# Graph attention layer with layer norms, residuals and a feed-forward block

A Trainium2 kernel in raw Bass, and a series of changes to it. Each change is traced through the code, then its result is given.

For each pair of edge chunks, gpsimd gathers node rows into a ring of buffers. The vector and scalar engines normalise them, and the tensor engine transposes and projects them in PSUM to form messages. A second loop reloads the messages, weights them by the softmax coefficients, and sums them per destination with matmuls against equality masks; the scalar engine builds these masks from transposed destination lines in `ps_f`. A node loop then adds the residuals and applies the feed-forward block. Each engine runs its own instruction stream, and only explicit semaphores, with `wait_count` skipping counts of zero or less, order the engines against each other.

## The inputs

The reference program's inputs, by name, type and shape:

~~~text
x: float32 [50000, 256]
src: int32 [12500]
dst: int32 [12500]
edge_type_2: int32 [12500]
edge_weight: float32 [12500]
L0_gnn_W_src: float32 [256, 256]
L0_gnn_W_dst: float32 [256, 256]
L0_gnn_att_src: float32 [2, 8, 32]
L0_gnn_att_dst: float32 [2, 8, 32]
L0_gnn_bias: float32 [256]
L0_gnn_ln1_g: float32 [256]
L0_gnn_ln1_b: float32 [256]
L0_gnn_ln2_g: float32 [256]
L0_gnn_ln2_b: float32 [256]
L0_gnn_ffn_W1: float32 [1024, 256]
L0_gnn_ffn_b1: float32 [1024]
L0_gnn_ffn_W2: float32 [256, 1024]
L0_gnn_ffn_b2: float32 [256]
~~~

## The kernel

This version passes the check below. Parts that the changes do not touch are left out, as marked.

~~~python
from contextlib import ExitStack
import numpy as np
import concourse.bass as bass
from concourse import mybir
F32 = mybir.dt.float32
F32R = mybir.dt.float32r
I32 = mybir.dt.int32
ALU = mybir.AluOpType
ACT = mybir.ActivationFunctionType
AX = mybir.AxisListType.X
P = 128
TG = 4
GR = TG * P
HEADS = 8
BLOCKS = P // HEADS
EPS = 1e-5
BIG = 1e30
NODES = 50000
class Step:
    def __init__(self, k, off, turn=2):
        self.k, self.off, self.turn = k, off, turn
    def __add__(self, d):
        return Step(self.k, self.off + d, self.turn)
    def __sub__(self, d):
        return Step(self.k, self.off - d, self.turn)
    @property
    def n(self):
        return self.turn * self.k + self.off
    def before(self, bufs):
        return (self.turn // bufs) * self.k + self.off // bufs
    @property
    def half(self):
        return self.before(2)
    @property
    def par(self):
        return self.off % 2
    def exists(self, count):
        return not isinstance(self.n, int) or 0 <= self.n < count
def chunks(j):
    return [Step(j.k, 2 * j.off + q, 2 * j.turn) for q in range(2)]
def wait_count(eng, sem, count):
    if not (isinstance(count, int) and count <= 0):
        eng.wait_ge(sem, count)
AB = 4
LAG = 2
XB = 8
XK = 4
RB = 4
MB = 4
SB = 20
SBN = 6
RO = 4
ENDS_KEPT = 4
SPLITS = 9
NB = 4
TURN_AT = (1, 8)
RSTD_AT = (14, 26, 78)
STATS2_AT = 12
RELU2_AT = 26
def steps(eng, body, first, last, lo, hi, turn=2):
    for s in range(first, lo):
        body(Step(0, s, turn))
    if hi > lo:
        with eng.Fori(lo // turn, hi // turn) as k:
            for s in range(turn):
                body(Step(k, s, turn))
    for s in range(max(lo, hi), last):
        body(Step(0, s, turn))
def build(nc, x, ends_cols, next_cols, type_cols, weight_cols, dst_line, w_src_t, w_dst_t,
          att_src, att_dst, bias, g1, b1, g2, b2, g1_cols, b1_cols, w1_t, ffn_b1_cols, w2_t, ffn_b2, out):
    NROWS, D = x.shape
    NT = NODES // P + 1
    NG = (NT + TG - 1) // TG
    NR = NT * P
    NCH = next_cols.shape[1]
    EP = NCH * P
    BW = EP // BLOCKS
    NPAIR = NCH // 2
    C = D // HEADS
    KC = D // P
    F = w1_t.shape[1]
    MF = F // P
    SC = 2 * HEADS
    WV = D + 2 * SC
    EMPTY = EP
    SQ = 32
    QS = P // SQ
    NQ = GR // SQ
    assert NB == XK and (XB - XK) * TG * D == 2 * AB * GR and (NPAIR - NB) % XB > XK and NPAIR % XB == 1
    assert D == KC * P and NODES < NR <= NROWS and NCH % 2 == 0 and NCH < P and EP % BLOCKS == 0 and NPAIR > RELU2_AT and NCH > RSTD_AT[2] and D == 2 * P and QS * KC * SQ == D
    sums = nc.dram_tensor("sums", (EP + P, D), F32, kind="Internal").ap()
    row_of = [nc.dram_tensor(f"row_of_{i}", (NROWS + P, 1), I32, kind="Internal").ap() for i in range(RB)]
    msgs = nc.dram_tensor("msgs", (EP, D), F32, kind="Internal").ap()
    line = nc.dram_tensor("line", (EP + 2, 1), I32, kind="Internal").ap()
    s_src = nc.dram_tensor("s_src", (EP, 1), I32, kind="Internal").ap()
    s_type = nc.dram_tensor("s_type", (EP, 1), I32, kind="Internal").ap()
    s_weight = nc.dram_tensor("s_weight", (EP, 1), I32, kind="Internal").ap()
    h_rows = [nc.dram_tensor(f"h_rows_{i}", (GR, D), F32, kind="Internal").ap() for i in range(2)]
    z_rows = [nc.dram_tensor(f"z_rows_{i}", (GR, D), F32, kind="Internal").ap() for i in range(2)]
# ... lines 100 to 102 left out
    with ExitStack() as ctx:
        def sb(name, shape, dt=F32):
            return ctx.enter_context(nc.sbuf_tensor(name, shape, dt))
        def sem(name):
            return ctx.enter_context(nc.semaphore(name))
# ... lines 108 to 110 left out
        ffn2 = [sb(f"ffn2_{n}", [P, MF, D], F32R) for n in ("hi", "lo")]
        ident = sb("ident", [P, P])
        ones, eps, unread = (sb(name, [P, 1]) for name in ("ones", "eps", "unread"))
        rows = sb("rows", [P, 6, D])
        hidden_bias = sb("hidden_bias", [P, MF])
        minus_half = sb("minus_half", [P, 2 * TG])
        node_rows = sb("node_rows", [P, NT], I32)
        xt = [sb(f"xt_{n}", [P, KC, GR], F32R) for n in ("hi", "lo")]
        zt = [sb(f"zt_{n}", [P, 2, KC, GR], F32R) for n in ("hi", "lo")]
        with nc.sbuf_tensor("xb_early", [P, XB - XK, TG, D], F32) as xb_early:
            pass
        act_hi = sb("act_hi", [P, AB, GR], F32R)
        act_lo = sb("act_lo", [P, AB, GR], F32R)
        xb = sb("xb", [P, XK, TG, D])
        h = sb("h", [P, 2, TG, D])
        stat = sb("stat", [P, TG, 6])
        mv = sb("mv", [P, 4, TG, 2])
        newton = sb("newton", [P, 4, TG])
        root = sb("root", [P, 4, TG])
        rstd = sb("rstd", [P, 4, TG])
        shift = sb("shift", [P, 4, TG])
        n_stat, n_mv = sb("n_stat", [P, TG, 6]), sb("n_mv", [P, TG, 2])
        n_var, n_mm = sb("n_var", [P, 2, TG]), sb("n_mm", [P, 2, TG])
        n_rstd, n_shift = sb("n_rstd", [P, 2, TG]), sb("n_shift", [P, 2, TG])
        ARENA = 23552
        arena = sb("arena", [P, ARENA])
        used = [0]
        def part(dims, dt=None):
            n = int(np.prod(dims))
            a = arena[:, used[0]:used[0] + n]
# ... lines 141 to 224 left out
        def pb(name):
            return ctx.enter_context(nc.psum_tensor(name, [P, 2, 512], F32))
# ... lines 227 to 251 left out
        def sem_pair(name):
            return [sem(f"{name}_{i}") for i in range(2)]
        rec_in, stored = (sem_pair(n) for n in ("rec_in", "stored"))
        msg_stored = [sem(f"msg_stored_{i}") for i in range(MB)]
        agg_stored = [sem(f"agg_stored_{i}") for i in range(RO)]
        x_in = [sem(f"x_in_{i}") for i in range(NB)]
        rows_stored = [sem(f"rows_stored_{i}") for i in range(RB)]
        gathered = [sem(f"gathered_{i}") for i in range(XB)]
        msg_loaded = [sem(f"msg_loaded_{i}") for i in range(SB // 2)]
        def gather_buf(f):
            b = f.off % XB
            return xb[:, b, :, :] if b < XK else xb_early[:, b - XK, :, :]
        def wide(a, dims):
            return a.to_broadcast(dims)
        def records_stored(eng):
            for i in range(RO):
                eng.wait_ge(agg_stored[i], 16 * ((NPAIR + RO - 1 - i) // RO))
        def loaded(j):
            b = j.off % SB
            return msg_soon[:, 2 * b:2 * b + 2, :] if b < SBN else msg_late[:, 2 * (b - SBN):2 * (b - SBN) + 2, :]
        def load_ends(eng, c):
            to = 2 * (NPAIR - ENDS_KEPT)
            eng.dma_start(fix_ends[c:to:2, :, :], sums[0:EP].rearrange("(j p c) d -> c j p d", p=P, c=2)[c][0:NPAIR - ENDS_KEPT, 0:P:P - 1, :]).then_inc(fix_in, 16)
        def by_quarter(a):
            return a.rearrange("p (q b f) -> p q b f", q=QS, b=KC)
        def by_half(a):
            return a.rearrange("p (b q f) -> p q b f", q=QS, b=KC)
        def acc(i):
            return ps_a if i.par == 0 else ps_t
        def tiles(g):
            return min(TG, NT - TG * g.n)
        def node_buf(g):
            return (g.off + NPAIR) % NB
        def front_stats(eng, f):
            wait_count(eng, x_stats, TG * f.n)
            for t in range(TG):
                eng.bn_stats(stat[:, t, :], gather_buf(f)[:, t, :]).then_inc(stat_step, 1)
            eng.wait_ge(stat_step, TG * f.n + TG)
            eng.sem_inc(dve_gate, 1)
            for t in range(TG):
                eng.bn_aggr(mv[:, f.off % 4, t, :], stat[:, t, :]).then_inc(x_stats, 1)
        def front_slots(q):
            return min(2, NPAIR - 2 * q), slice(2 * (q % 2), 2 * (q % 2) + min(2, NPAIR - 2 * q))
        def front_root(eng, q):
            pairs, at = front_slots(q)
            eng.wait_ge(x_stats, TG * (2 * q + pairs))
            eng.activation(root[:, at, :], mv[:, at, :, 1], ACT.Sqrt, bias=eps[:, :], scale=1.0).then_inc(x_root, 1)
        def front_rstd(eng, q):
            pairs, at = front_slots(q)
            eng.wait_ge(x_root, q + 1)
            wait_count(eng, h_ready, TG * (2 * q - 2))
            eng.reciprocal(root[:, at, :], root[:, at, :]).then_inc(x_pow, 1)
            eng.wait_ge(x_pow, 3 * q + 1)
            eng.scalar_tensor_tensor(out=rstd[:, at, :], in0=root[:, at, :], scalar=-0.5, in1=root[:, at, :],
# ... lines 306 to 308 left out
                                     op0=ALU.add, op1=ALU.mult).then_inc(x_pow, 1)
            eng.wait_ge(x_pow, 3 * q + 3)
            eng.scalar_tensor_tensor(out=rstd[:, at, :], in0=newton[:, at, :], scalar=1.5, in1=root[:, at, :],
                                     op0=ALU.add, op1=ALU.mult).then_inc(x_rstd, 1)
            eng.wait_ge(x_rstd, q + 1)
            eng.scalar_tensor_tensor(out=shift[:, at, :], in0=mv[:, at, :, 0], scalar=-1.0, in1=rstd[:, at, :],
                                     op0=ALU.mult, op1=ALU.mult).then_inc(x_scaled, 1)
        def front_relu(eng, f):
            eng.wait_ge(x_scaled, f.n // 2 + 1)
            wait_count(eng, xt_turned, KC * (f.n - 1))
            for t in range(TG):
                eng.activation(h[:, f.par, t, :], gather_buf(f)[:, t, :], ACT.Relu,
                               bias=shift[:, f.off % 4, t:t + 1], scale=rstd[:, f.off % 4, t:t + 1]).then_inc(h_ready, 1)
        def front_turn(eng, f):
            eng.wait_ge(h_ready, TG * f.n + TG)
            wait_count(eng, xt_lo, KC * f.n)
            for k in range(KC):
                for t in range(TG):
                    ins = eng.transpose(ps_t[:, k, t * P:(t + 1) * P], h[:, f.par, t, k * P:(k + 1) * P],
                                        ident[:, :])
                ins.then_inc(xt_turned, 1)
        def front_hi(eng, f):
            wait_count(eng, xs_done, TG * (f.n - 1))
            for k in range(KC):
                eng.wait_ge(xt_turned, KC * f.n + k + 1)
                eng.copy(zt[0][:, f.par, k, :], ps_t[:, k, :]).then_inc(xt_hi, 1)
        def front_lo(eng, f):
            wait_count(eng, xs_done, TG * (f.n - 1))
            for k in range(KC):
                eng.wait_ge(xt_hi, KC * f.n + k + 1)
                eng.tensor_tensor(zt[1][:, f.par, k, :], ps_t[:, k, :], zt[0][:, f.par, k, :].bitcast(F32),
                                  ALU.subtract).then_inc(xt_lo, 1)
        def front_project(eng, f, t, c1):
            if t == 0:
                eng.wait_ge(xt_lo, KC * f.n + KC)
            if t < 2:
                wait_count(eng, xs_out, 2 * (f.n - 1) + 1)
                to = ps_x[:, t, 0:c1]
            else:
                wait_count(eng, msg_made, 2 * (f.n - 2) + t - 1)
                wait_count(eng, xs_out, 2 * (f.n - 1))
                to = (ps_f if f.par == 0 else ps_a)[:, t - 2, 0:c1]
            n = 0
            for k in range(KC):
                for a, b in ((0, 0), (0, 1), (1, 0)):
                    ins = eng.matmul(to, zt[a][:, f.par, k, t * P:(t + 1) * P],
                                     proj[b][:, k, 0:c1], start=(n == 0), stop=(n == 3 * KC - 1))
                    n += 1
            ins.then_inc(xs_done, 1)
        PAIR_LOOP = (NPAIR, NPAIR, XB)
        SUM_LOOP = (NPAIR, NPAIR, SB)
        NODE_LOOP = (NG, NG, 4)
        block = ctx.enter_context(nc.Block())
        @block.sync
        def _(sp):
            sp.dma_start(edge_ends.rearrange("p c o -> p (c o)"), ends_cols).then_inc(cols_in, 16)
            sp.dma_start(next_i, next_cols).then_inc(cols_in, 16)
            sp.dma_start(type_i, type_cols).then_inc(cols_in, 16)
            sp.dma_start(ew, weight_cols).then_inc(cols_in, 16)
            sp.dma_start(line_row, dst_line).then_inc(line_in, 16)
            def quarter(q):
                return slice(SQ * q, SQ * q + SQ)
            def rows_of(a, q):
                return a.rearrange("(q b f) n -> q f b n", q=QS, b=KC)[q]
            def cols_of(a, q):
                return a.rearrange("o (q b f) -> q f (b o)", q=QS, b=KC)[q]
# ... lines 375 to 382 left out
            for n, a in enumerate((bias, g1, b1, g2, b2, ffn_b2)):
                sp.dma_start(rows[:, n, :], a.to_broadcast([P, D])).then_inc(rows_in, 16)
            sp.wait_ge(line_in, 16)
            sp.wait_ge(in_order, 1)
            sp.dma_start(line_ch[0:NCH, :], bass.AP(line.tensor, 0, [[P, NCH], [1, P + 2]])).then_inc(line_ch_in, 16)
            sp.wait_ge(empty_set, 1)
            sp.wait_ge(rows_in, 16 * (7 + 2 * QS))
            sp.dma_start(sums[EMPTY:EMPTY + P, :], rows[:, 0, :]).then_inc(empty_stored, 16)
            for i in range(RB):
                sp.dma_start(row_of[i][0:NR, :].rearrange("(p t) o -> p (t o)", p=P), node_rows[:, :]).then_inc(rows_cleared, 16)
            def load_nodes(g):
                b = node_buf(g)
                if g.n < NB:
                    sp.wait_ge(h_ready, TG * (NPAIR - NB + g.n + 1))
                wait_count(sp, nh_ready, TG * (g.n - NB + 1))
                sp.sem_inc(sp_gate, 1)
                wait_count(sp, x_res_ready, g.n - NB + 1)
                sp.dma_start(xb[:, b, 0:tiles(g), :], x_tiles[:, bass.ds(TG * g.n, tiles(g)), :]).then_inc(x_in[b], 16)
            def pair(j):
                if not j.exists(NPAIR):
                    return
                sp.wait_ge(msg_made, 2 * j.n + 2)
                sp.dma_start(msgs.rearrange("(j p c) d -> j p c d", p=P, c=2)[j.n],
                             msg_out[:, j.off % MB, :, :]).then_inc(msg_stored[j.off % MB], 16)
                g = j.n - (NPAIR - NB - 2)
                if 0 <= g < NB:
                    load_nodes(Step(0, g, 4))
            steps(sp, pair, 0, NPAIR, *PAIR_LOOP)
            def load_pair(j):
# ... lines 412 to 421 left out
                sp.dma_start(loaded(j), msgs.rearrange("(j p c) d -> j p c d", p=P, c=2)[j.n]).then_inc(msg_loaded[b // 2], 16)
            def sum_pair(j):
                load_pair(j + SB - 1)
                if not j.exists(NPAIR):
                    return
                b = 2 * (j.off % RO)
                if j.n == NPAIR - 1:
                    for k in range(NPAIR - ENDS_KEPT - RO, NPAIR - ENDS_KEPT):
                        sp.wait_ge(agg_stored[k % RO], 16 * (k // RO + 1))
                    for c in range(2):
                        load_ends(sp, c)
                sp.wait_ge(rec_made, j.n + 1)
                if j.n >= NPAIR - ENDS_KEPT:
                    for c in range(2):
                        sp.dma_start(fix_ends[2 * j.n + c:2 * j.n + c + 1, :, :], rec_out[0:P:P - 1, b + c, :]).then_inc(fix_in, 16)
                sp.dma_start(sums[0:EP].rearrange("(j p c) d -> j p c d", p=P, c=2)[j.n],
                             rec_out[:, b:b + 2, :]).then_inc(agg_stored[j.off % RO], 16)
            steps(sp, sum_pair, 1 - SB, NPAIR, *SUM_LOOP)
            def quarters(n, tile, rows_n, stored_n, landed, turned, to):
# ... lines 441 to 444 left out
                for q in range(QS):
                    sp.dma_start(to[SQ * q:SQ * q + SQ, :, :], rows_n[n % 2].rearrange("(j n) (q e) -> q n j e", n=SQ, q=QS)[q]).then_inc(landed, 16)
            def nodes(i):
                g, o, n, b = i + 4, i - 1, i + 1, i + 3
# ... lines 449 to 464 left out
        def _(pool):
            pool.memset(ident[:, :], 0.0).then_inc(consts, 1)
            pool.memset(ones[:, :], 1.0).then_inc(consts, 1)
            pool.memset(eps[:, :], EPS).then_inc(consts, 1)
# ... lines 469 to 472 left out
            pool.iota(chunk_i[:, 0:1], pattern=[[1, 1]], base=0, channel_multiplier=1).then_inc(consts, 1)
            pool.iota(chunk_i[:, 1:2], pattern=[[1, 1]], base=EP + 1, channel_multiplier=1).then_inc(consts, 1)
            pool.memset(bounds, 1.0).then_inc(consts, 1)
            pool.iota(flag_i, pattern=[[1, 1]], base=NROWS, channel_multiplier=1).then_inc(consts, 1)
            pool.wait_ge(consts, 10)
            pool.affine_select(out=ident[:, :], in_=ident[:, :], compare_op=ALU.not_equal, fill=1.0, base=0,
# ... lines 479 to 487 left out
            with pool.If(disorder > 0):
                pool.wait_ge(weights_split, 2 * KC)
                pool.dma_start(all_dst, line_row[0:1, 1:EP + 1].to_broadcast([P, EP])).then_inc(all_in, 16)
                pool.iota(all_num, pattern=[[1, BW]], base=0, channel_multiplier=0).then_inc(num_ready, 1)
                pool.wait_ge(ranked, 2)
                pool.wait_ge(all_in, 16)
                pool.wait_ge(num_ready, 1)
                with pool.Fori(0, NCH) as c:
# ... lines 496 to 499 left out
                    for to, at, n in ((s_src, 0, 2), (line, 1, 3), (s_type, 0, 4), (s_weight, 0, 5)):
                        pool.indirect_dma_start(to, bass.IndirectOffsetOnAxis(ap=moved[:, at:at + 1], axis=0),
                                                moved[:, n:n + 1], None).then_inc(sorted_out, 16)
                    pool.wait_ge(sorted_out, 64 * c + 64)
                    pool.sem_inc(pool_gate, 1)
# ... lines 505 to 507 left out
                pool.wait_ge(sorted_in, 16 * 5)
            pool.memset(flag_f, 0.0).then_inc(in_order, 1)
            def gather(j):
                if not j.exists(NPAIR):
                    return
                b = j.off % XB
                for t in range(TG):
                    wait_count(pool, h_ready, TG * (j.n - XB) + t + 1)
                    at = edge_ends[:, 2 * j.n + t % 2, 1 - t // 2:2 - t // 2]
                    pool.indirect_dma_start(gather_buf(j)[:, t, :], None, x,
                                            bass.IndirectOffsetOnAxis(ap=at, axis=0)).then_inc(gathered[b], 16)
            def place(c):
                if c.n in RSTD_AT:
                    input_rstd(Step(0, RSTD_AT.index(c.n), 4))
                b = c.off % RB
                wait_count(pool, rows_stored[b], 16 * c.before(RB))
                pool.sem_inc(pool_gate, 1)
                pool.indirect_dma_start(row_of[b], bass.IndirectOffsetOnAxis(ap=records[:, c.n, 0:1], axis=0),
                                        records[:, c.n, 1:2], None).then_inc(rows_stored[b], 16)
            def input_rstd(g):
                pool.wait_ge(n_prepared, 2 * g.n + 2)
                wait_count(pool, nh_ready, TG * (g.n - 1))
                pool.tensor_tensor(n_rstd[:, g.par, :], n_var[:, g.par, :], minus_half[:, 0:TG], ALU.pow).then_inc(n_pow, 1)
                pool.wait_ge(n_pow, g.n + 1)
                pool.tensor_tensor(n_shift[:, g.par, :], n_mm[:, g.par, :], n_rstd[:, g.par, :], ALU.mult).then_inc(n_scaled, 1)
            def pair(j):
                gather(j)
            pool.wait_ge(in_order, 1)
            steps(pool, pair, 0, NPAIR, *PAIR_LOOP)
            pool.wait_ge(target_ready, 1)
            pool.wait_ge(rows_cleared, 16 * RB)
            steps(pool, place, 0, NCH, NCH, NCH, RB)
            for i in range(RB):
                pool.wait_ge(rows_stored[i], 16 * ((NCH + RB - 1 - i) // RB))
            pool.wait_ge(rec_made, 1)
            for to, of in zip([node_rows[:, :]] + [other_rows[:, i, :] for i in range(RB - 1)], row_of):
                pool.dma_start(to, of[0:NR, :].rearrange("(p t) o -> p (t o)", p=P)).then_inc(node_rows_in, 16)
            def gather_records(g):
                wait_count(pool, rec_in[g.par], 64 * g.half)
                wait_count(pool, y_made, 2 * (g.n - 1))
                pool.sem_inc(pool_gate, 1)
                for t in range(tiles(g)):
                    at = node_rows[:, TG * g.n + t:TG * g.n + t + 1]
                    pool.indirect_dma_start(rec[:, g.par, t, :], None, sums,
                                            bass.IndirectOffsetOnAxis(ap=at, axis=0)).then_inc(rec_in[g.par], 16)
            def first_rstd(n):
                pool.wait_ge(y_prepared, 2 * n.n + 2)
                wait_count(pool, z_ready, n.n)
                pool.tensor_tensor(y_rstd, y_var, minus_half[:, 0:TG], ALU.pow).then_inc(y_pow, 1)
                pool.wait_ge(y_pow, n.n + 1)
                pool.tensor_tensor(y_shift, y_mm, y_rstd, ALU.mult).then_inc(y_scaled, 1)
            def second_rstd(o):
                pool.wait_ge(u_prepared, o.n + 1)
                pool.tensor_tensor(u_rstd, u_var, minus_half[:, 0:TG], ALU.pow).then_inc(u_scaled, 1)
            def input_residual(n):
                b = node_buf(n)
                pool.wait_ge(x_in[b], 16 * (n.before(NB) + 1))
                wait_count(pool, out_ready, n.n - NB + 1)
                pool.tensor_tensor(x_res[:, n.off % NB], xb[:, b, :, :], wide(rows[:, 4:5, :], [P, TG, D]), ALU.add).then_inc(x_res_ready, 1)
            def first_residual(n):
                pool.wait_ge(z_ready, n.n + 1)
# ... lines 569 to 577 left out
            def input_lo(a):
                pool.wait_ge(nt_hi, KC * a.n + KC)
                pool.tensor_tensor(xt[1][:, :, :], h_t, xt[0][:, :, :].bitcast(F32), ALU.subtract).then_inc(nt_lo, KC)
            def z_rest(n):
                pool.wait_ge(zt_hi, KC * n.n + KC)
                pool.tensor_tensor(zt[1][:, n.par, :, :], z_t, zt[0][:, n.par, :, :].bitcast(F32), ALU.subtract).then_inc(zt_lo, KC)
# ... lines 584 to 610 left out
            pool.wait_ge(masks_made, 1)
            pool.indirect_dma_start(sums, bass.IndirectOffsetOnAxis(ap=fix_pos[0:NCH, :], axis=0), fix_rec[0:NCH, :], None).then_inc(fix_stored, 16)
            input_residual(Step(0, 1, 4))
            pool.wait_ge(node_rows_set, RB - 1)
            pool.wait_ge(fix_stored, 16)
            for g in range(2):
# ... lines 617 to 619 left out
        def _(act):
            act.dma_start(w_src, w_src_t.rearrange("(k p) n -> p k n", p=P)).then_inc(weights_in, 16)
            act.dma_start(w_dst, w_dst_t.rearrange("(k p) n -> p k n", p=P)).then_inc(weights_in, 16)
            for n, a in enumerate((att_src[0:1], att_src[1:2], att_dst[0:1], att_dst[1:2])):
                act.dma_start(att[:, n, :], a.to_broadcast([P, D])).then_inc(weights_in, 16)
            act.wait_ge(consts, 13)
            act.wait_ge(weights_in, 16 * 6)
# ... lines 627 to 631 left out
            def ffn_hi():
                act.wait_ge(setup_step, 16 + KC + 1 + D // SQ)
                for k in range(KC):
                    act.copy(lift[0][:, k, :], w_lift[:, k, :]).then_inc(proj_hi_ready, 1)
                for k in range(KC):
                    act.copy(ffn1[0][:, k, :], w1[:, k, :]).then_inc(proj_hi_ready, 1)
                act.copy(ffn2[0][:, :, :], w2).then_inc(proj_hi_ready, 1)
            def pair(j):
                src = ps_f if j.par == 0 else ps_a
                if (j + 1).exists(NPAIR):
                    front_hi(act, j + 1)
                if (j + 3).exists(NPAIR):
                    front_relu(act, j + 3)
                if j.n % 2 == 0 and (j + 4).exists(NPAIR):
                    front_root(act, j.n // 2 + 2)
                if j.exists(NPAIR):
                    act.wait_ge(xs_done, TG * j.n + 2)
                    wait_count(act, msg_made, 2 * (j.n - 1))
                    act.copy(base[:, 2 * j.par:2 * j.par + 2, :], ps_x[:, :, 0:D])
                    act.copy(dst_sc[:, 2 * j.n:2 * j.n + 2, :], ps_x[:, :, D:WV]).then_inc(xs_out, 1)
                    act.wait_ge(xs_done, TG * j.n + TG)
                    act.copy(src_sc[:, 2 * j.n:2 * j.n + 2, :], src[:, :, D:D + SC]).then_inc(xs_out, 1)
                if j.n == 2:
                    ffn_hi()
            steps(act, pair, -4, NPAIR, *PAIR_LOOP)
            def input_relu(a):
                act.wait_ge(n_scaled, a.n + 1)
                wait_count(act, nt_turned, KC * min(a.n - 1, 2))
                wait_count(act, h_stored, 16 * (a.n - 3))
                for t in range(TG):
                    to, of = h[:, a.par, t, :], xb[:, node_buf(a), t, :]
                    act.activation(by_half(to) if a.n < 2 else to, by_quarter(of) if a.n < 2 else of, ACT.Relu,
                                   bias=n_shift[:, a.par, t:t + 1], scale=n_rstd[:, a.par, t:t + 1]).then_inc(nh_ready, 1)
            act.wait_ge(alpha_turned, 1)
            act.copy(cand[0:NCH], ps_t[0:NCH, :, :].rearrange("p k (q e) -> p (k q) e", q=4)).then_inc(alpha_copied, 1)
            for g in range(2):
                input_relu(Step(0, g, 4))
            act.wait_ge(diff_ready, 2)
            act.activation(prob[0:NCH], prob[0:NCH], ACT.Exp).then_inc(exp_ready, 1)
            act.activation(unread[:, :], ones[:, :], ACT.Gelu)
            def equals(j):
                act.wait_ge(line_turned, j.n + 1)
                wait_count(act, agg_done, j.n - 1)
                two = slice(2 * j.par, 2 * j.par + 2)
                for q in range(2):
                    act.activation(distance[:, 2 * j.par + q, :], ps_f[:, j.par, q * P:(q + 1) * P], ACT.Abs,
                                   bias=minus_dst[:, 2 * j.n + q:2 * j.n + q + 1], scale=1.0).then_inc(distance_made, 1)
                act.wait_ge(distance_made, 2 * j.n + 2)
                act.activation(eq[:, two, :], distance[:, two, :], ACT.Relu, bias=ones[:, :], scale=-1.0).then_inc(eq_ready, 1)
            def gelu(i, m):
                n = MF * i.n + m
                act.wait_ge(f_done, n + 1)
                wait_count(act, act_used, n + 1 - AB)
                act.activation(act_hi[:, m % AB, :], ps_f[:, m % 2, :], ACT.Gelu, bias=hidden_bias[:, m:m + 1]).then_inc(act_hi_ready, 1)
                act.activation(ps_f[:, m % 2, :], ps_f[:, m % 2, :], ACT.Gelu, bias=hidden_bias[:, m:m + 1]).then_inc(act_f_ready, 1)
            def input_hi(a):
                wait_count(act, lifted, TG * a.n)
# ... lines 689 to 714 left out
            def nodes(i):
# ... lines 716 to 722 left out
                for m in range(MF):
# ... lines 724 to 731 left out
                    gelu(i, m)
            def sum_pair(j):
                equals(j)
                if j.n - 1 in TURN_AT:
                    input_hi(Step(0, TURN_AT.index(j.n - 1), 4))
                if j.n == RELU2_AT:
                    input_relu(Step(0, 2, 4))
# ... lines 739 to 742 left out
        def _(dve):
            def link(ins, s, n):
                ins.then_inc(s, 1)
                dve.wait_ge(s, n)
# ... lines 747 to 762 left out
            for c0, c1, of in ((0, D, w_src), (D, WV, proj_f)):
                for k in range(KC):
                    dve.wait_ge(proj_hi_ready, k + 1 if c0 == 0 else KC + k + 1)
                    dve.tensor_tensor(proj[1][:, k, c0:c1], of[:, k, :], proj[0][:, k, c0:c1].bitcast(F32), ALU.subtract).then_inc(weights_split, 1)
            def ffn_scale():
                dve.wait_ge(rows_in, 16 * (7 + 2 * QS))
                for k in range(KC):
                    dve.tensor_scalar(w1[:, k, :], w1[:, k, :], g1_col[:, k:k + 1], None, ALU.mult).then_inc(setup_step, 1)
                dve.tensor_tensor(rows[:, 2, :], rows[:, 2, :], rows[:, 5, :], ALU.add).then_inc(setup_step, 1)
                for q in range(QS):
                    for k in range(KC):
                        p, c = slice(SQ * q, SQ * q + SQ), SQ * (KC * q + k)
                        dve.tensor_tensor(w_lift[p, k, c:c + SQ], w_lift[p, k, c:c + SQ], ident[p, p], ALU.add).then_inc(setup_step, 1)
            def ffn_lo():
                dve.wait_ge(proj_hi_ready, 4 * KC + 1)
# ... lines 778 to 835 left out
            def pair(j):
                if (j - 1).exists(NPAIR):
                    message(j - 1)
                if (j + 1).exists(NPAIR):
                    front_lo(dve, j + 1)
                if (j + 5).exists(NPAIR):
                    dve.wait_ge(gathered[(j + 5).off % XB], 64 * ((j + 5).before(XB) + 1))
                    front_stats(dve, j + 5)
                if j.n == -4:
                    dve.wait_ge(line_ch_in, 16)
                    dve.tensor_copy(line_f[0:NCH], line_ch[0:NCH]).then_inc(bounds_step, 1)
                if j.n == NPAIR - 2:
                    input_stats(Step(0, 0, 4))
                if j.n % 2 == 0 and (j + 4).exists(NPAIR):
                    front_rstd(dve, j.n // 2 + 2)
                if j.n == -4:
                    dve.wait_ge(bounds_turned, 1)
                    dve.tensor_copy(bounds, ps_x[:, 0, 0:3 * NCH].rearrange("p (a c) -> p a c", a=3)).then_inc(bounds_step, 1)
                    dve.wait_ge(hidden_in, 16 * (1 + 2 * QS))
                    dve.wait_ge(hidden_pe, 1)
                    dve.tensor_tensor(hidden_bias[:, :], hidden_bias[:, :], ps_a[:, 1, 0:MF], ALU.add).then_inc(hidden_made, 1)
                if j.n == 1:
                    ffn_scale()
                if j.n == 3:
                    ffn_lo()
                if j.n == 6:
                    masks_equal()
                if j.n == 8:
                    masks_limits()
                if j.n == 10:
                    masks_carried()
                if j.n == 12:
                    masks_fixed()
                if j.n in score_ends:
                    scores(*score_ends[j.n])
            count = [0]
            def step(ins):
                count[0] += 1
                ins.then_inc(mask_step, 1)
            def settle():
                dve.wait_ge(mask_step, count[0])
            C = slice(0, NCH)
# ... lines 878 to 952 left out
            def tick(ins):
                ticks[0] += 1
                ins.then_inc(scan_step, 1)
                dve.wait_ge(scan_step, ticks[0])
            C = slice(0, NCH)
            def scan(to, mask, of, first, op0, op1, turn=1):
                for hd in range(HEADS):
                    dve.tensor_tensor_scan(to[C, hd, ::turn], mask[C, ::turn], of[C, hd, ::turn], first, op0, op1).then_inc(scan_step, 1)
                ticks[0] += HEADS
                dve.wait_ge(scan_step, ticks[0])
# ... lines 963 to 1007 left out
            def weigh(j):
                b = j.off % SB
                dve.wait_ge(msg_loaded[b // 2], 32 * j.before(SB) + (32 if (j - j.n % 2 + 1).exists(NPAIR) else 16))
                m = loaded(j).rearrange("p c (h d) -> p c h d", h=HEADS)
                dve.tensor_tensor(m, m, alpha[:, 2 * j.n:2 * j.n + 2, :].rearrange("p c (h o) -> p c h o", o=1).to_broadcast([P, 2, HEADS, D // HEADS]),
                                  ALU.mult).then_inc(vals_ready, 1)
            def record(j):
                dve.wait_ge(agg_done, j.n + 1)
                wait_count(dve, agg_stored[j.off % RO], 16 * j.before(RO))
                dve.tensor_tensor(rec_out[:, 2 * (j.off % RO):2 * (j.off % RO) + 2, :], ps_a[:, j.par, :].rearrange("p (c d) -> p c d", c=2),
                                  wide(rows[:, 0:1, :], [P, 2, D]), ALU.add).then_inc(rec_made, 1)
            def sum_pair(j):
                if j.exists(NPAIR):
                    weigh(j)
                if (j - 1).exists(NPAIR):
                    record(j - 1)
                if j.n - 2 in TURN_AT:
                    input_lo(Step(0, TURN_AT.index(j.n - 2), 4))
                if j.n == STATS2_AT:
                    input_stats(Step(0, 2, 4))
# ... lines 1028 to 1047 left out
            def turn(n, landed, of, to, turned):
                dve.wait_ge(landed, 64 * (n + 1))
                dve.transpose(to.rearrange("p k n -> p (k n)"), of.rearrange("p j (k f) -> p k j f", k=KC)).then_inc(turned, 1)
            def turn_input(a):
                wait_count(dve, nt_lo, KC * a.n)
                turn(a.n - 2, h_quarters, hq, h_t, h_turned)
            def turn_z(n):
                wait_count(dve, zt_lo, KC * n.n)
                turn(n.n - 1, z_quarters, zq, z_t, z_turned)
            def input_lo(a):
                for k in range(KC):
                    dve.wait_ge(nt_hi, KC * a.n + k + 1)
                    dve.tensor_tensor(xt[1][:, k, :], ps_t[:, k, :], xt[0][:, k, :].bitcast(F32), ALU.subtract).then_inc(nt_lo, 1)
            def z_rest(n):
                for k in range(KC):
                    dve.wait_ge(zt_hi, KC * n.n + k + 1)
                    dve.tensor_tensor(zt[1][:, n.par, k, :], ps_t[:, k, :], zt[0][:, n.par, k, :].bitcast(F32),
                                      ALU.subtract).then_inc(zt_lo, 1)
# ... lines 1066 to 1083 left out
            def centre(o):
                for t in range(TG):
                    dve.scalar_tensor_tensor(out=u[:, t, :], in0=u[:, t, :], scalar=u_mv[:, t, 0:1], in1=rows[:, 3, :],
                                             op0=ALU.subtract, op1=ALU.mult).then_inc(out_step, 1)
# ... lines 1088 to 1096 left out
            def act_rest(i, m):
                n = MF * i.n + m
                dve.wait_ge(act_f_ready, n + 1)
                wait_count(dve, act_used, n + 1 - AB)
                dve.tensor_tensor(act_lo[:, m % AB, :], ps_f[:, m % 2, :], act_hi[:, m % AB, :].bitcast(F32),
                                  ALU.subtract).then_inc(act_lo_ready, 1)
# ... lines 1103 to 1144 left out
            steps(dve, sum_pair, 0, NPAIR + 1, *SUM_LOOP)
            dve.wait_ge(node_rows_in, 16 * RB)
            for i in range(RB - 1):
                link(dve.tensor_tensor(node_rows[:, :], node_rows[:, :], other_rows[:, i, :], ALU.min), node_rows_set, i + 1)
# ... lines 1149 to 1154 left out
        def _(pe):
            pe.wait_ge(consts, 13)
            pe.wait_ge(flag_sum, 3)
            pe.matmul(ps_a[0:1, 0, 0:1], flag_f, ones[:, :], start=True, stop=True).then_inc(flag_pe, 1)
            pe.wait_ge(hidden_in, 16 * (1 + 2 * QS))
            for m in range(MF):
                for k in range(KC):
# ... lines 1162 to 1164 left out
            def pair(j):
                if j.n == 1:
                    pe.wait_ge(hidden_made, 1)
                if (j + 1).exists(NPAIR):
                    front_turn(pe, j + 1)
                if j.exists(NPAIR):
                    for t in range(TG):
                        front_project(pe, j, t, WV if t < 2 else D + SC)
# ... lines 1173 to 1187 left out
            pe.transpose(ps_f[0:HEADS, 0, 0:NCH], scan_b[0:NCH, :, 0], ident[0:NCH, 0:NCH])
            pe.transpose(ps_f[0:HEADS, 0, P:P + NCH], scan_b[0:NCH, :, P - 1], ident[0:NCH, 0:NCH]).then_inc(ends_turned, 1)
            pe.wait_ge(carry_ready, 2)
            pe.transpose(ps_f[0:NCH, 1, 0:HEADS], fin[0:HEADS, :], ident[0:HEADS, 0:HEADS])
            pe.transpose(ps_f[0:NCH, 1, HEADS:2 * HEADS], gin[0:HEADS, :], ident[0:HEADS, 0:HEADS]).then_inc(carry_turned, 1)
            pe.wait_ge(sums_ready, 1)
            pe.matmul(ps_f[0:NCH, 0, 0:HEADS], up[0:NCH, :], scan_b[0:NCH, :, P - 1], start=True, stop=True, skip_group_check=True)
            pe.matmul(ps_f[0:NCH, 0, HEADS:2 * HEADS], down[0:NCH, :], scan_b[0:NCH, :, 0], start=True, stop=True, skip_group_check=True).then_inc(sums_carried, 1)
            pe.wait_ge(coef_ready, 1)
            for k in range(2):
                for q in range(4):
                    ins = pe.transpose(ps_t[:, k, q * P:q * P + NCH], edge_p[0:NCH, 4 * k + q, :], ident[0:NCH, 0:NCH])
                ins.then_inc(coef_turned, 1)
            def line(j):
                wait_count(pe, distance_made, 2 * (j.n - 1))
                for q in range(2):
                    at = 2 * j.n + q + 1
                    ins = pe.transpose(ps_f[:, j.par, q * P:(q + 1) * P], dst_f[:, at:at + 1].to_broadcast([P, P]), ident[:, :])
                ins.then_inc(line_turned, 1)
            def sum_pair(j):
                if (j + 1).exists(NPAIR):
                    line(j + 1)
                if j.exists(NPAIR):
                    pe.wait_ge(eq_ready, j.n + 1)
                    pe.wait_ge(vals_ready, j.n + 1)
                    wait_count(pe, rec_made, j.n - 1)
                    for q in range(2):
                        ins = pe.matmul(ps_a[:, j.par, q * D:(q + 1) * D], eq[:, 2 * j.par + q, :], loaded(j)[:, q, :],
                                        start=True, stop=True, skip_group_check=True)
                    ins.then_inc(agg_done, 1)
                if j.n in TURN_AT:
                    turn_input(Step(0, TURN_AT.index(j.n), 4))
                if j.n == TURN_AT[0] + 3:
                    for t in range(TG):
                        lift_tile(Step(0, 0, 4), t)
# ... lines 1223 to 1254 left out
            def lift_tile(a, t):
                if t >= tiles(a):
                    return
                if t == 0:
                    pe.wait_ge(nt_lo, KC * a.n + KC)
                if t % 2 == 0:
                    wait_count(pe, y_made, 2 * a.n - 1 + t // 2)
                to = ps_x[:, t // 2, (t % 2) * D:(t % 2 + 1) * D]
                j = 0
                for k in range(KC):
                    for b, c in ((0, 0), (0, 1), (1, 0)):
                        ins = pe.matmul(to, xt[b][:, k, t * P:(t + 1) * P], lift[c][:, k, :],
                                        start=(j == 0 and t % 2 == 0), stop=(j == 3 * KC - 1), skip_group_check=True)
                        j += 1
                ins.then_inc(lifted, TG - t if t == tiles(a) - 1 else 1)
            def turn_z(n, front):
                pe.wait_ge(z_ready, n.n + 1)
# ... lines 1272 to 1286 left out
                            lift_tile(a, t)
                    if m < LAG and back:
                        ffn2_piece(o, MF - LAG + m)
                    if m >= LAG and on:
                        ffn2_piece(i, m - LAG)
                    if m in (5, 6) and front and on:
                        lift_tile(a, 2 * m - 10)
                        lift_tile(a, 2 * m - 9)
            pe.wait_ge(weights_split, SPLITS)
            steps(pe, sum_pair, -1, NPAIR, *SUM_LOOP)
            pe.wait_ge(fix_step, 1)
            pe.wait_ge(rec_made, NPAIR)
            pe.matmul(ps_a[0:NCH, 0, 0:D], up[0:NCH, :], fix_ends[0:NCH, 1, :], start=True, stop=True).then_inc(fix_pe, 1)
            steps(pe, nodes, -1, NG + 1, *NODE_LOOP)
def kernel(x, src, dst, edge_type_2, edge_weight, L0_gnn_W_src, L0_gnn_W_dst, L0_gnn_att_src, L0_gnn_att_dst,
           L0_gnn_bias, L0_gnn_ln1_g, L0_gnn_ln1_b, L0_gnn_ln2_g, L0_gnn_ln2_b, L0_gnn_ffn_W1, L0_gnn_ffn_b1,
           L0_gnn_ffn_W2, L0_gnn_ffn_b2):
    import concourse.bacc as bacc
    from concourse.bass_utils import run_bass_kernel_spmd
# ... lines 1306 to 1312 left out
    def padded(v, fill):
        return np.concatenate([v, np.full(ep - e, fill, v.dtype)])
    def columns(v, parts=P):
        return np.ascontiguousarray(v.reshape(-1, parts).T)
# ... lines 1317 to 1342 left out
    args = {k: nc.dram_tensor(f"in_{k}", v.shape, mybir.dt.from_np(v.dtype), kind="ExternalInput").ap()
            for k, v in put.items()}
    out = nc.dram_tensor("out_0", (rows, d), F32, kind="ExternalOutput").ap()
# ... lines 1346 to 1349 left out
~~~

## The check

Each version is built for the chip and then run in the instruction-level simulator with its race detector on. The run must end, and the outputs must be finite and agree with the reference within bounds. A version can fail by a data race (a PSUM bank conflict among them), a semaphore race, a deadlock, NaN or inf, wrong values, a read of memory that it has not written, or a refusal by the build. The simulator fills memory that was never written with NaN and refuses most reads of bytes that still belong to an earlier tile.

## Change 1, to the kernel above

This one passes the check and is taken as given; some later changes start from it.

~~~diff
--- before.py
+++ after.py
@@ -43,8 +43,7 @@
         eng.wait_ge(sem, count)
 AB = 4
 LAG = 2
-XB = 8
-XK = 4
+XB = 4
 RB = 4
 MB = 4
 SB = 20
@@ -54,7 +53,8 @@
 SPLITS = 9
 NB = 4
 TURN_AT = (1, 8)
-RSTD_AT = (14, 26, 78)
+PLACE_AT = range(4, 49, 3)
+RSTD_AT = (len(PLACE_AT) + 8, len(PLACE_AT) + 18, len(PLACE_AT) + 58)
 STATS2_AT = 12
 RELU2_AT = 26
 def steps(eng, body, first, last, lo, hi, turn=2):
@@ -86,8 +86,7 @@
     SQ = 32
     QS = P // SQ
     NQ = GR // SQ
-    assert NB == XK and (XB - XK) * TG * D == 2 * AB * GR and (NPAIR - NB) % XB > XK and NPAIR % XB == 1
-    assert D == KC * P and NODES < NR <= NROWS and NCH % 2 == 0 and NCH < P and EP % BLOCKS == 0 and NPAIR > RELU2_AT and NCH > RSTD_AT[2] and D == 2 * P and QS * KC * SQ == D
+    assert D == KC * P and NODES < NR <= NROWS and NCH % 2 == 0 and NCH < P and EP % BLOCKS == 0 and NPAIR > max(RELU2_AT, PLACE_AT[-1]) and NCH > RSTD_AT[2] and D == 2 * P and QS * KC * SQ == D
     sums = nc.dram_tensor("sums", (EP + P, D), F32, kind="Internal").ap()
     row_of = [nc.dram_tensor(f"row_of_{i}", (NROWS + P, 1), I32, kind="Internal").ap() for i in range(RB)]
     msgs = nc.dram_tensor("msgs", (EP, D), F32, kind="Internal").ap()
@@ -117,11 +116,9 @@
         node_rows = sb("node_rows", [P, NT], I32)
         xt = [sb(f"xt_{n}", [P, KC, GR], F32R) for n in ("hi", "lo")]
         zt = [sb(f"zt_{n}", [P, 2, KC, GR], F32R) for n in ("hi", "lo")]
-        with nc.sbuf_tensor("xb_early", [P, XB - XK, TG, D], F32) as xb_early:
-            pass
         act_hi = sb("act_hi", [P, AB, GR], F32R)
         act_lo = sb("act_lo", [P, AB, GR], F32R)
-        xb = sb("xb", [P, XK, TG, D])
+        xb = sb("xb", [P, XB, TG, D])
         h = sb("h", [P, 2, TG, D])
         stat = sb("stat", [P, TG, 6])
         mv = sb("mv", [P, 4, TG, 2])
@@ -258,9 +255,6 @@
         rows_stored = [sem(f"rows_stored_{i}") for i in range(RB)]
         gathered = [sem(f"gathered_{i}") for i in range(XB)]
         msg_loaded = [sem(f"msg_loaded_{i}") for i in range(SB // 2)]
-        def gather_buf(f):
-            b = f.off % XB
-            return xb[:, b, :, :] if b < XK else xb_early[:, b - XK, :, :]
         def wide(a, dims):
             return a.to_broadcast(dims)
         def records_stored(eng):
@@ -285,7 +279,7 @@
         def front_stats(eng, f):
             wait_count(eng, x_stats, TG * f.n)
             for t in range(TG):
-                eng.bn_stats(stat[:, t, :], gather_buf(f)[:, t, :]).then_inc(stat_step, 1)
+                eng.bn_stats(stat[:, t, :], xb[:, f.off % XB, t, :]).then_inc(stat_step, 1)
             eng.wait_ge(stat_step, TG * f.n + TG)
             eng.sem_inc(dve_gate, 1)
             for t in range(TG):
@@ -317,7 +311,7 @@
             eng.wait_ge(x_scaled, f.n // 2 + 1)
             wait_count(eng, xt_turned, KC * (f.n - 1))
             for t in range(TG):
-                eng.activation(h[:, f.par, t, :], gather_buf(f)[:, t, :], ACT.Relu,
+                eng.activation(h[:, f.par, t, :], xb[:, f.off % XB, t, :], ACT.Relu,
                                bias=shift[:, f.off % 4, t:t + 1], scale=rstd[:, f.off % 4, t:t + 1]).then_inc(h_ready, 1)
         def front_turn(eng, f):
             eng.wait_ge(h_ready, TG * f.n + TG)
@@ -514,7 +508,7 @@
                 for t in range(TG):
                     wait_count(pool, h_ready, TG * (j.n - XB) + t + 1)
                     at = edge_ends[:, 2 * j.n + t % 2, 1 - t // 2:2 - t // 2]
-                    pool.indirect_dma_start(gather_buf(j)[:, t, :], None, x,
+                    pool.indirect_dma_start(xb[:, b, t, :], None, x,
                                             bass.IndirectOffsetOnAxis(ap=at, axis=0)).then_inc(gathered[b], 16)
             def place(c):
                 if c.n in RSTD_AT:
@@ -532,11 +526,14 @@
                 pool.tensor_tensor(n_shift[:, g.par, :], n_mm[:, g.par, :], n_rstd[:, g.par, :], ALU.mult).then_inc(n_scaled, 1)
             def pair(j):
                 gather(j)
+                if j.n == PLACE_AT[0]:
+                    pool.wait_ge(target_ready, 1)
+                    pool.wait_ge(rows_cleared, 16 * RB)
+                if j.n in PLACE_AT:
+                    place(Step(0, PLACE_AT.index(j.n), NCH))
             pool.wait_ge(in_order, 1)
             steps(pool, pair, 0, NPAIR, *PAIR_LOOP)
-            pool.wait_ge(target_ready, 1)
-            pool.wait_ge(rows_cleared, 16 * RB)
-            steps(pool, place, 0, NCH, NCH, NCH, RB)
+            steps(pool, place, len(PLACE_AT), NCH, NCH, NCH, RB)
             for i in range(RB):
                 pool.wait_ge(rows_stored[i], 16 * ((NCH + RB - 1 - i) // RB))
             pool.wait_ge(rec_made, 1)
~~~

## Change 2, on top of change 1

~~~diff
--- before.py
+++ after.py
@@ -270,6 +270,9 @@
             return a.rearrange("p (q b f) -> p q b f", q=QS, b=KC)
         def by_half(a):
             return a.rearrange("p (b q f) -> p q b f", q=QS, b=KC)
+        def line_at(j, q):
+            at = (j.off // 2 % 2) * 2 * P + q * P
+            return ps_f[:, j.par, at:at + P]
         def acc(i):
             return ps_a if i.par == 0 else ps_t
         def tiles(g):
@@ -309,7 +312,7 @@
                                      op0=ALU.mult, op1=ALU.mult).then_inc(x_scaled, 1)
         def front_relu(eng, f):
             eng.wait_ge(x_scaled, f.n // 2 + 1)
-            wait_count(eng, xt_turned, KC * (f.n - 1))
+            wait_count(eng, xt_turned, f.n - 1)
             for t in range(TG):
                 eng.activation(h[:, f.par, t, :], xb[:, f.off % XB, t, :], ACT.Relu,
                                bias=shift[:, f.off % 4, t:t + 1], scale=rstd[:, f.off % 4, t:t + 1]).then_inc(h_ready, 1)
@@ -320,14 +323,14 @@
                 for t in range(TG):
                     ins = eng.transpose(ps_t[:, k, t * P:(t + 1) * P], h[:, f.par, t, k * P:(k + 1) * P],
                                         ident[:, :])
-                ins.then_inc(xt_turned, 1)
+            ins.then_inc(xt_turned, 1)
         def front_hi(eng, f):
-            wait_count(eng, xs_done, TG * (f.n - 1))
+            wait_count(eng, xs_done, 2 * (f.n - 1))
+            eng.wait_ge(xt_turned, f.n + 1)
             for k in range(KC):
-                eng.wait_ge(xt_turned, KC * f.n + k + 1)
                 eng.copy(zt[0][:, f.par, k, :], ps_t[:, k, :]).then_inc(xt_hi, 1)
         def front_lo(eng, f):
-            wait_count(eng, xs_done, TG * (f.n - 1))
+            wait_count(eng, xs_done, 2 * (f.n - 1))
             for k in range(KC):
                 eng.wait_ge(xt_hi, KC * f.n + k + 1)
                 eng.tensor_tensor(zt[1][:, f.par, k, :], ps_t[:, k, :], zt[0][:, f.par, k, :].bitcast(F32),
@@ -348,7 +351,8 @@
                     ins = eng.matmul(to, zt[a][:, f.par, k, t * P:(t + 1) * P],
                                      proj[b][:, k, 0:c1], start=(n == 0), stop=(n == 3 * KC - 1))
                     n += 1
-            ins.then_inc(xs_done, 1)
+            if t % 2 == 1:
+                ins.then_inc(xs_done, 1)
         PAIR_LOOP = (NPAIR, NPAIR, XB)
         SUM_LOOP = (NPAIR, NPAIR, SB)
         NODE_LOOP = (NG, NG, 4)
@@ -642,11 +646,11 @@
                 if j.n % 2 == 0 and (j + 4).exists(NPAIR):
                     front_root(act, j.n // 2 + 2)
                 if j.exists(NPAIR):
-                    act.wait_ge(xs_done, TG * j.n + 2)
+                    act.wait_ge(xs_done, 2 * j.n + 1)
                     wait_count(act, msg_made, 2 * (j.n - 1))
                     act.copy(base[:, 2 * j.par:2 * j.par + 2, :], ps_x[:, :, 0:D])
                     act.copy(dst_sc[:, 2 * j.n:2 * j.n + 2, :], ps_x[:, :, D:WV]).then_inc(xs_out, 1)
-                    act.wait_ge(xs_done, TG * j.n + TG)
+                    act.wait_ge(xs_done, 2 * j.n + 2)
                     act.copy(src_sc[:, 2 * j.n:2 * j.n + 2, :], src[:, :, D:D + SC]).then_inc(xs_out, 1)
                 if j.n == 2:
                     ffn_hi()
@@ -667,11 +671,12 @@
             act.activation(prob[0:NCH], prob[0:NCH], ACT.Exp).then_inc(exp_ready, 1)
             act.activation(unread[:, :], ones[:, :], ACT.Gelu)
             def equals(j):
-                act.wait_ge(line_turned, j.n + 1)
+                if j.n < 2:
+                    act.wait_ge(line_turned, 1)
                 wait_count(act, agg_done, j.n - 1)
                 two = slice(2 * j.par, 2 * j.par + 2)
                 for q in range(2):
-                    act.activation(distance[:, 2 * j.par + q, :], ps_f[:, j.par, q * P:(q + 1) * P], ACT.Abs,
+                    act.activation(distance[:, 2 * j.par + q, :], line_at(j, q), ACT.Abs,
                                    bias=minus_dst[:, 2 * j.n + q:2 * j.n + q + 1], scale=1.0).then_inc(distance_made, 1)
                 act.wait_ge(distance_made, 2 * j.n + 2)
                 act.activation(eq[:, two, :], distance[:, two, :], ACT.Relu, bias=ones[:, :], scale=-1.0).then_inc(eq_ready, 1)
@@ -1196,14 +1201,15 @@
                     ins = pe.transpose(ps_t[:, k, q * P:q * P + NCH], edge_p[0:NCH, 4 * k + q, :], ident[0:NCH, 0:NCH])
                 ins.then_inc(coef_turned, 1)
             def line(j):
-                wait_count(pe, distance_made, 2 * (j.n - 1))
+                wait_count(pe, distance_made, 2 * (j.n - 3))
                 for q in range(2):
                     at = 2 * j.n + q + 1
-                    ins = pe.transpose(ps_f[:, j.par, q * P:(q + 1) * P], dst_f[:, at:at + 1].to_broadcast([P, P]), ident[:, :])
-                ins.then_inc(line_turned, 1)
+                    ins = pe.transpose(line_at(j, q), dst_f[:, at:at + 1].to_broadcast([P, P]), ident[:, :])
+                if j.n == 1:
+                    ins.then_inc(line_turned, 1)
             def sum_pair(j):
-                if (j + 1).exists(NPAIR):
-                    line(j + 1)
+                if (j + 2).exists(NPAIR):
+                    line(j + 2)
                 if j.exists(NPAIR):
                     pe.wait_ge(eq_ready, j.n + 1)
                     pe.wait_ge(vals_ready, j.n + 1)
@@ -1290,7 +1296,7 @@
                         lift_tile(a, 2 * m - 10)
                         lift_tile(a, 2 * m - 9)
             pe.wait_ge(weights_split, SPLITS)
-            steps(pe, sum_pair, -1, NPAIR, *SUM_LOOP)
+            steps(pe, sum_pair, -2, NPAIR, *SUM_LOOP)
             pe.wait_ge(fix_step, 1)
             pe.wait_ge(rec_made, NPAIR)
             pe.matmul(ps_a[0:NCH, 0, 0:D], up[0:NCH, :], fix_ends[0:NCH, 1, :], start=True, stop=True).then_inc(fix_pe, 1)
~~~

The change signals `xt_turned` once and `xs_done` twice per pair, spreads `line` over four slots of `ps_f`, two pairs ahead, and limits `line_turned` to the first two pairs. Two things are to be checked: whether `equals` reads a slot only after its transposes have landed, and whether the `distance_made` wait keeps `line` from writing a `ps_f` bank while the scalar engine reads it.

`line(1)` attaches `line_turned` to its second transpose, and `line(0)` is issued before it. Transposes are matmuls, which complete in program order, so `act.wait_ge(line_turned, 1)` covers pairs 0 and 1. From pair 2 on, `wait_count(act, agg_done, j.n - 1)` waits for the last matmul of pair j − 2, and that `sum_pair` issues the transposes of pair j before its matmuls. Both sides address through `line_at`, so each slot is filled before it is read.

The wait in `line` asks for `2 * (j.n - 3)`. With two increments a pair, it covers reads through pair j − 4, the previous user of the slot. However, `ps_f[:, j.par, at:at + P]` puts pairs j and j − 2 in one 2 KiB bank. In `sum_pair` 0, `line(2)` asks for −2, which `wait_count` skips. It writes columns 256 to 511 of `ps_f[:, 0]` while `equals` of pair 0, released by `line(1)`, may be reading columns 0 to 127. The Trainium skill's page "PSUM — Partial Sum Buffer" states that such accesses collide even on disjoint columns.

Verdict: it fails with a data race.

Result: the version failed with a data race.

~~~text
PsumBankConflict: PSUM bank conflict (core 0): Activation READ(ps_f) and the earlier PE WRITE(ps_f) both use PSUM bank 4, partitions 0-31, and nothing orders them: the earlier instruction is PE instruction #1624 and engine Activation is only synchronized with PE instructions through #1622. Two engines may not access one 2048-byte PSUM bank within the same 32-partition quadrant at the same time, reads included and whether or not their bytes overlap (here partitions 0-127 on PE and 0-127 on Activation): the bank is one single-ported RAM per partition and the hardware does not arbitrate. On trn2 the NEFF runs to completion and NRT reports TRAINIUM_NC_ERROR_TYPE_PSUM_COLLISION (NRT_EXEC_COMPLETED_WITH_ERR, code 1004), a colliding read can return corrupted data and a colliding Activation or DVE write is mostly dropped; measured for every pairing of a PE write, an Activation read or write and a DVE read or write in one block, clean across quadrants and across banks. Order the two with a semaphore wait, or put them on different banks. (neuron-cc's scheduler fences such pairs, in a pass concourse does not run; Tile serializes the accesses to each PSUM bank.)
[cut]
~~~

## Change 3, on top of change 1

~~~diff
--- before.py
+++ after.py
@@ -309,7 +309,7 @@
                                      op0=ALU.mult, op1=ALU.mult).then_inc(x_scaled, 1)
         def front_relu(eng, f):
             eng.wait_ge(x_scaled, f.n // 2 + 1)
-            wait_count(eng, xt_turned, KC * (f.n - 1))
+            wait_count(eng, xt_turned, f.n - 1)
             for t in range(TG):
                 eng.activation(h[:, f.par, t, :], xb[:, f.off % XB, t, :], ACT.Relu,
                                bias=shift[:, f.off % 4, t:t + 1], scale=rstd[:, f.off % 4, t:t + 1]).then_inc(h_ready, 1)
@@ -320,14 +320,14 @@
                 for t in range(TG):
                     ins = eng.transpose(ps_t[:, k, t * P:(t + 1) * P], h[:, f.par, t, k * P:(k + 1) * P],
                                         ident[:, :])
-                ins.then_inc(xt_turned, 1)
+            ins.then_inc(xt_turned, 1)
         def front_hi(eng, f):
-            wait_count(eng, xs_done, TG * (f.n - 1))
+            wait_count(eng, xs_done, 2 * (f.n - 1))
+            eng.wait_ge(xt_turned, f.n + 1)
             for k in range(KC):
-                eng.wait_ge(xt_turned, KC * f.n + k + 1)
                 eng.copy(zt[0][:, f.par, k, :], ps_t[:, k, :]).then_inc(xt_hi, 1)
         def front_lo(eng, f):
-            wait_count(eng, xs_done, TG * (f.n - 1))
+            wait_count(eng, xs_done, 2 * (f.n - 1))
             for k in range(KC):
                 eng.wait_ge(xt_hi, KC * f.n + k + 1)
                 eng.tensor_tensor(zt[1][:, f.par, k, :], ps_t[:, k, :], zt[0][:, f.par, k, :].bitcast(F32),
@@ -348,7 +348,8 @@
                     ins = eng.matmul(to, zt[a][:, f.par, k, t * P:(t + 1) * P],
                                      proj[b][:, k, 0:c1], start=(n == 0), stop=(n == 3 * KC - 1))
                     n += 1
-            ins.then_inc(xs_done, 1)
+            if t % 2 == 1:
+                ins.then_inc(xs_done, 1)
         PAIR_LOOP = (NPAIR, NPAIR, XB)
         SUM_LOOP = (NPAIR, NPAIR, SB)
         NODE_LOOP = (NG, NG, 4)
@@ -642,11 +643,11 @@
                 if j.n % 2 == 0 and (j + 4).exists(NPAIR):
                     front_root(act, j.n // 2 + 2)
                 if j.exists(NPAIR):
-                    act.wait_ge(xs_done, TG * j.n + 2)
+                    act.wait_ge(xs_done, 2 * j.n + 1)
                     wait_count(act, msg_made, 2 * (j.n - 1))
                     act.copy(base[:, 2 * j.par:2 * j.par + 2, :], ps_x[:, :, 0:D])
                     act.copy(dst_sc[:, 2 * j.n:2 * j.n + 2, :], ps_x[:, :, D:WV]).then_inc(xs_out, 1)
-                    act.wait_ge(xs_done, TG * j.n + TG)
+                    act.wait_ge(xs_done, 2 * j.n + 2)
                     act.copy(src_sc[:, 2 * j.n:2 * j.n + 2, :], src[:, :, D:D + SC]).then_inc(xs_out, 1)
                 if j.n == 2:
                     ffn_hi()
@@ -667,7 +668,8 @@
             act.activation(prob[0:NCH], prob[0:NCH], ACT.Exp).then_inc(exp_ready, 1)
             act.activation(unread[:, :], ones[:, :], ACT.Gelu)
             def equals(j):
-                act.wait_ge(line_turned, j.n + 1)
+                if j.n < 2:
+                    act.wait_ge(line_turned, 1)
                 wait_count(act, agg_done, j.n - 1)
                 two = slice(2 * j.par, 2 * j.par + 2)
                 for q in range(2):
@@ -1200,12 +1202,14 @@
                 for q in range(2):
                     at = 2 * j.n + q + 1
                     ins = pe.transpose(ps_f[:, j.par, q * P:(q + 1) * P], dst_f[:, at:at + 1].to_broadcast([P, P]), ident[:, :])
-                ins.then_inc(line_turned, 1)
+                if j.n == 1:
+                    ins.then_inc(line_turned, 1)
             def sum_pair(j):
-                if (j + 1).exists(NPAIR):
-                    line(j + 1)
                 if j.exists(NPAIR):
                     pe.wait_ge(eq_ready, j.n + 1)
+                if (j + 2).exists(NPAIR):
+                    line(j + 2)
+                if j.exists(NPAIR):
                     pe.wait_ge(vals_ready, j.n + 1)
                     wait_count(pe, rec_made, j.n - 1)
                     for q in range(2):
@@ -1290,7 +1294,7 @@
                         lift_tile(a, 2 * m - 10)
                         lift_tile(a, 2 * m - 9)
             pe.wait_ge(weights_split, SPLITS)
-            steps(pe, sum_pair, -1, NPAIR, *SUM_LOOP)
+            steps(pe, sum_pair, -2, NPAIR, *SUM_LOOP)
             pe.wait_ge(fix_step, 1)
             pe.wait_ge(rec_made, NPAIR)
             pe.matmul(ps_a[0:NCH, 0, 0:D], up[0:NCH, :], fix_ends[0:NCH, 1, :], start=True, stop=True).then_inc(fix_pe, 1)
~~~

The change signals `xt_turned` once and `xs_done` twice per pair, issues `line` two pairs ahead after the `eq_ready` wait, and signals `line_turned` once. Two things are to be checked: whether the new `xs_done` thresholds hold back writes to `zt` until its earlier projections have finished, and whether `agg_done` alone ensures that `equals` reads transposes that have landed from pair 2 on.

`front_project` increments `xs_done` under `if t % 2 == 1:`, so a pair adds two, after tiles 1 and 3. `front_hi` and `front_lo` write the half `f.par` of `zt`, last read by the projections of pair f − 2. Both wait for `2 * (f.n - 1)`, every increment of pairs 0 to f − 2. The Trainium skill's page "TensorE: Matmul & The Clock Gate" states that matmuls start and end in program order, so the increment on tile 3 follows all 24 matmuls of its pair. The half is free when it is overwritten.

In `sum_pair` of pair j − 2, the tensor engine issues `line` for pair j, then the two matmuls of pair j − 2, the second carrying `agg_done`. In `equals`, `wait_count(act, agg_done, j.n - 1)` counts through that matmul, so by the same order the transposes of pair j have landed. Pairs 0 and 1 wait for `line_turned`, set by the second transpose of `line(1)`, behind `line(0)`. From pair 2 on, `line` of pair j also follows the `eq_ready` wait of pair j − 2, the last pair read from its bank, and that count comes after both `Abs` reads, so no bank is rewritten while it is read. Each read therefore finds its columns complete.

Verdict: it passes the check.

Result: the version passed the check.

## Change 4, on top of change 3

~~~diff
--- before.py
+++ after.py
@@ -270,6 +270,9 @@
             return a.rearrange("p (q b f) -> p q b f", q=QS, b=KC)
         def by_half(a):
             return a.rearrange("p (b q f) -> p q b f", q=QS, b=KC)
+        def line_at(j, q):
+            at = (j.off // 2 % 2) * 2 * P + q * P
+            return ps_f[:, j.par, at:at + P]
         def acc(i):
             return ps_a if i.par == 0 else ps_t
         def tiles(g):
@@ -673,7 +676,7 @@
                 wait_count(act, agg_done, j.n - 1)
                 two = slice(2 * j.par, 2 * j.par + 2)
                 for q in range(2):
-                    act.activation(distance[:, 2 * j.par + q, :], ps_f[:, j.par, q * P:(q + 1) * P], ACT.Abs,
+                    act.activation(distance[:, 2 * j.par + q, :], line_at(j, q), ACT.Abs,
                                    bias=minus_dst[:, 2 * j.n + q:2 * j.n + q + 1], scale=1.0).then_inc(distance_made, 1)
                 act.wait_ge(distance_made, 2 * j.n + 2)
                 act.activation(eq[:, two, :], distance[:, two, :], ACT.Relu, bias=ones[:, :], scale=-1.0).then_inc(eq_ready, 1)
@@ -1205,11 +1208,10 @@
                 if j.n == 1:
                     ins.then_inc(line_turned, 1)
             def sum_pair(j):
-                if j.exists(NPAIR):
-                    pe.wait_ge(eq_ready, j.n + 1)
                 if (j + 2).exists(NPAIR):
                     line(j + 2)
                 if j.exists(NPAIR):
+                    pe.wait_ge(eq_ready, j.n + 1)
                     pe.wait_ge(vals_ready, j.n + 1)
                     wait_count(pe, rec_made, j.n - 1)
                     for q in range(2):
~~~

The change makes `equals` read the `line` transposes from four slots of `ps_f` through `line_at`, and moves the `eq_ready` wait behind `line`. Two things are to be checked: whether the `distance_made` wait in `line` keeps the tensor engine out of a `ps_f` bank that `equals` is reading, and whether `line` and `equals` choose the same slot for every pair, with its transposes landed before the read.

`line` keeps `wait_count(pe, distance_made, 2 * (j.n - 1))`. Each `equals` adds two to `distance_made`, one per `Abs` read, so the count covers all reads through pair j − 2. That pair is the last reader of bank `j.par` before `line` of pair j writes it, and pair j − 1 uses the other bank. The tensor engine stays out of a bank being read, even with the `eq_ready` wait moved behind `line`.

`equals` now reads `line_at(j, q)`, but the transposes in `line` still write `ps_f[:, j.par, q * P:(q + 1) * P]`, columns 0 to 255 for every pair. For pairs 0 and 1, `j.off // 2 % 2` is 0 and the columns agree. For pair 2 it is 1. `agg_done` shows that `line(2)` has landed in columns 0 to 255 of `ps_f[:, 0]`, yet the first `Abs` reads columns 256 to 383. The earlier projections into `ps_f` use `D + SC` = 272 columns, so 112 of those 128 columns are covered by neither writer. The read takes in unwritten PSUM.

Verdict: it reads memory that it has not written, or goes out of bounds.

Result: the version read memory that it had not written, or went out of bounds.

~~~text
RuntimeError: Attempt to read data for psum tensor ps_f (id: 3) accessed memory that's partially uninitialized
~~~
